# A change to a kernel

A Trainium2 kernel in raw Bass. Each change is traced through the code before it is run; then its result is given, and at the end why.

## The inputs

From the reference program:

~~~python
kernel_name = 'mk_flamingo_gated_d2_seqx_r8_8a2b3d'
~~~

The reference program's inputs, by name, type and shape:

~~~text
x: float32 [16, 64, 256]
ctx_1024: float32 [16, 64, 128]
mask_BxS2_bf1: bool [16, 64]
g_xattn: float32 [2]
g_ffn: float32 [2]
L0_xattn_Wq: float32 [256, 256]
L0_xattn_bq: float32 [256]
L0_xattn_Wk: float32 [128, 256]
L0_xattn_bk: float32 [256]
L0_xattn_Wv: float32 [128, 256]
L0_xattn_bv: float32 [256]
L0_xattn_Wkv_dca: float32 [128, 512]
L0_xattn_bkv_dca: float32 [512]
L0_xattn_qn_w: float32 [16]
L0_xattn_qn_b: float32 [16]
L0_xattn_kn_w: float32 [16]
L0_xattn_kn_b: float32 [16]
L0_xattn_kn_dca_w: float32 [16]
L0_xattn_kn_dca_b: float32 [16]
L0_xattn_Wo: float32 [256, 256]
L0_xattn_bo: float32 [256]
L0_ffn_gate_w: float32 [16, 256]
L0_ffn_Wg: float32 [16, 256, 64]
L0_ffn_Wu: float32 [16, 256, 64]
L0_ffn_Wd: float32 [16, 64, 256]
L0_ffn_sWg: float32 [256, 64]
L0_ffn_sWu: float32 [256, 64]
L0_ffn_sWd: float32 [64, 256]
L0_ffn_shared_gate_w: float32 [256, 1]
L1_xattn_Wq: float32 [256, 2048]
L1_xattn_Wk: float32 [128, 1024]
L1_xattn_Wv: float32 [128, 1024]
L1_xattn_Wo: float32 [2048, 256]
L1_ffn_lut: float32 [16]
L1_ffn_gate_idx: int32 [688, 256]
L1_ffn_up_idx: int32 [688, 256]
L1_ffn_down_idx: int32 [256, 688]
~~~

## The kernel

This version passes the check below. Parts that the changes do not touch are left out, as marked.

~~~python
from contextlib import ExitStack
import numpy as np
import concourse.bass as bass
from concourse import mybir
ALU = mybir.AluOpType
ACT = mybir.ActivationFunctionType
F32 = mybir.dt.float32
F32R = mybir.dt.float32r
BF16 = mybir.dt.bfloat16
I32 = mybir.dt.int32
U32 = mybir.dt.uint32
U8 = mybir.dt.uint8
AX = mybir.AxisListType.X
P = 128
B, S, D = 16, 64, 256
DV = 128
GROUPS = 4
TG = B * S // GROUPS
BG = TG // S
TILES = TG // P
# ... lines 21 to 26 left out
E, F, TOPK = 16, 64, 4
EC = E * F // P
NL = E + 2
H1, HD1, KV1 = 16, 128, 8
HALF = H1 // 2
PAIRS1 = HALF // 2
# ... lines 33 to 40 left out
MASKED = 1e30
NVEC = D + D
NVK = 2 * D
NCOL = 6
NWA = 2 * DC * D + 4 * D
NWC = DC * D + 2 * D
GB = 2 * DC * 4 * F + 2 * D
NWS = DC * 2 * F + D + DC * NL
GCW = HG * D + HG // 2 * 2 * DV + HG * D
NCONST = P + 2 + E
# ... lines 51 to 62 stand in the diff
    ctx = ExitStack()
    with ctx:
        def sb(name, shape, dt=F32):
            return ctx.enter_context(nc.sbuf_tensor(name, shape, dt))[:]
        def sem(name):
            return ctx.enter_context(nc.semaphore(name))
        def signals(phase, **per_group):
            return {k: Signal(sem(f"{phase}_{k}"), n) for k, n in per_group.items()}
        ps = ctx.enter_context(nc.psum_tensor("ps", [P, 8, 512], F32))[:]
        x = sb("x", [P, GROUPS * TILES, D])
        ctx_T = sb("ctx_T", [P, B * S])
        ctx_n = sb("ctx_n", [P, TILES, DV])
# ... lines 75 to 83 left out
        mask_rows = sb("mask_rows", [1, 2, TG], BF16)
# ... lines 85 to 92 left out
        xT_hi = sb("xT_hi", [P, DC, TG], F32R)
        xT_lo = sb("xT_lo", [P, DC, TG], F32R)
# ... lines 95 to 100 left out
        with nc.sbuf_tensor("workA", [P, 13248], F32) as early, \
                nc.sbuf_tensor("workAr", [P, 4 * TG + 2 * DC * TG], F32R) as early_r:
            workA, workAr = early[:], early_r[:]
        wM_hi = sb("wM_hi", [P, H1, D], F32R)
# ... lines 105 to 108 left out
        workr = sb("workr", [P, 8 * TG + NSEL], F32R)
# ... lines 110 to 148 left out
        waited = sem("waited")
        const_in, gates_in, x0_in, x_in, ctxT_in, vec_in, lut_in, mask_in = (
            sem(n) for n in ("const_in", "gates_in", "x0_in", "x_in", "ctxT_in", "vec_in", "lut_in", "mask_in"))
        wA1_in, wA2_in, wS_in, sel_in, setup_pool, setup_act, setup_dve, out_done = (
            sem(n) for n in ("wA1_in", "wA2_in", "wS_in", "sel_in", "setup_pool", "setup_act", "setup_dve", "out_done"))
        front = signals("front", stat=4, var_ready=1, rstd_ready=1, xn_ready=2, xT_done=1, hi_ready=1, lo_ready=1)
        A = signals("A", dve=4, act=1, ctx_hi=2, ctx_lo=2, kv_done=2, q_done=1, kv_ready=6, q_ready=1,
# ... lines 156 to 158 left out
                    o_done=1, o_biased=1, x_done=1, prep_hi=1, prep_lo=1)
        centred, wA_hi_ready, wA_lo_ready = sem("centred"), sem("wA_hi_ready"), sem("wA_lo_ready")
        A_prep_in = sem("A_prep_in")
        CH = EC + 1
        Bp = signals("B", dve=12, logits_done=1, shifted=1, exp_ready=1, gate_ready=1, comb_ready=2,
                     combT_done=1, combT_hi=1, combT_lo=1, gu_done=CH, tanh_ready=CH, h1=CH, h2=CH, bc_done=CH,
                     h3=CH, h_hi=CH, h_lo=CH, out_done=1, x_done=TILES, join_done=4, join_hi=4, join_lo=4)
        B_prep_in = sem("B_prep_in")
        C = signals("C", mask_ready=2, ctx_masked=TILES, cx_hi=1, cx_lo=1, q_done=2 * PAIRS1, q_ready=2 * PAIRS1,
                    scores_done=4, maxed=4, shifted=4, exp_ready=4, summed=4, recip_ready=4, probs_ready=4,
                    pT_done=4, pT_hi=4, pT_lo=4, z_done=2 * BG, z_hi=2 * BG, z_lo=2 * BG, out_done=2, x_done=2,
                    bits=4 * 3, level1=8 * 3, chosen=3 * 3, dec_hi=3, dec_lo=3)
# ... lines 171 to 176 stand in the diff
            for t in range(TILES):
                dve.wait_ge(*front["stat"].at(f, t + 1))
                dve.sem_inc(waited, 1)
                nc.vector.bn_aggr(mv[:, t, :], stats[:, t, :]).then_inc(*front["stat"].up())
            dve.wait_ge(*front["stat"].at(f, 4))
            nc.vector.tensor_scalar(ve, mv[:, :, 1], 1e-5, None, ALU.add).then_inc(*front["var_ready"].up())
        def front_norm(dve, f, g):
            dve.wait_ge(*front["rstd_ready"].at(f, 1))
            for t in range(TILES):
                nc.vector.tensor_scalar(xn[:, t, :], x[:, g * TILES + t, :], mv[:, t, 0:1], rstd[:, t:t + 1],
# ... lines 187 to 193 left out
        def turn(src, to):
            for c in range(DC):
                for t in range(TILES):
                    last = nc.tensor.transpose(ps[:, to, c * TG + t * P:c * TG + (t + 1) * P],
# ... lines 198 to 214 left out
        def mm3(out, l_hi, l_lo, r_hi, r_lo, start, stop, loose=False):
            for i, (l, r) in enumerate(((l_hi, r_hi), (l_hi, r_lo), (l_lo, r_hi))):
                last = nc.tensor.matmul(out, l, r, start=start and i == 0, stop=stop and i == 2)
            return last
# ... lines 219 to 231 left out
        kx = take(DC * BG * PAIRS0 * S).rearrange("p (k a n) -> p k a n", a=PAIRS0, n=S)
        qx = take(2 * DC * TG).rearrange("p (k h n) -> p k h n", h=2, n=S)
# ... lines 234 to 237 left out
        ctxm = [take_r(TG).rearrange("p (b n) -> p b n", b=BG) for _ in range(4)]
        aT_hi, aT_lo = (take_r(DC * TG).rearrange("p (c n) -> p c n", c=DC) for _ in range(2))
        def ctx_rows(g, lo, hi):
            return ctx_T[:, bass.ds(g * TG, TG)].rearrange("p (b n) -> p b n", b=BG)[:, :, lo:hi]
        def pe_A_kv(pe, n):
            pe.wait_ge(*A["ctx_hi"].at(n, 2))
            pe.wait_ge(*A["ctx_lo"].at(n, 2))
            for t in range(TILES):
                m = [c.rearrange("p b n -> p (b n)")[:, t * P:(t + 1) * P] for c in ctxm]
                mm3(ps[:, 4 + t, :], m[0], m[1], wkv_hi, wkv_lo, True, False)
                mm3(ps[:, 4 + t, :], m[2], m[3], wkvd_hi, wkvd_lo, False, True).then_inc(*A["kv_done"].up())
        def pe_A_q(pe, n):
            x_split(pe, n)
            for t in range(TILES):
                for c in range(DC):
                    last = mm3(ps[:, 6, t * D:(t + 1) * D], xT_hi[:, c, t * P:(t + 1) * P],
                               xT_lo[:, c, t * P:(t + 1) * P], wq_hi[:, c, :], wq_lo[:, c, :], c == 0, c == DC - 1)
            last.then_inc(*A["q_done"].up())
        def pe_A_turn(pe, n):
            pe.wait_ge(*A["scaled"].at(n, 1))
            for k in range(2):
                for c in range(DC):
                    for t in range(TILES):
                        last = nc.tensor.transpose(ps[:, 4 + k, c * TG + t * P:c * TG + (t + 1) * P],
                                                   qk4[:, t, k, c * P:(c + 1) * P], ident)
                last.then_inc(*A["qT_done"].up())
        def pe_A_scores(pe, n, t):
            pe.wait_ge(*A["kT_ready"].at(n, 2 * PAIRS0))
            pe.wait_ge(*A["qx_ready"].at(n, 2))
            for c in range(DC):
                o = ps[:, 2 * t + c, :].rearrange("p (a b n) -> p a b n", a=PAIRS0, b=2)
                for b in range(2):
                    k = c * BG + 2 * t + b
# ... lines 271 to 276 left out
        def act_A_square(act, n):
            act.wait_ge(*A["kv_ready"].at(n, 4))
            act.wait_ge(*A["q_ready"].at(n, 1))
# ... lines 280 to 304 left out
        def dve_A_q(dve, n):
            dve.wait_ge(*A["q_done"].at(n, 1))
            nc.vector.tensor_tensor(qk4[:, :, 0, :], ps[:, 6, :].rearrange("p (t n) -> p t n", t=TILES),
                                    bc_mid(bq, TILES), ALU.add).then_inc(*A["q_ready"].up())
# ... lines 309 to 358 left out
        def pe_A_out(pe, g):
            pe.wait_ge(*A["an_hi"].at(g, 1))
            pe.wait_ge(*A["an_lo"].at(g, 1))
            for t in range(TILES):
                for c in range(DC):
                    last = mm3(ps[:, 7, t * D:(t + 1) * D], aT_hi[:, c, t * P:(t + 1) * P],
# ... lines 365 to 409 left out
        def dve_A_add(dve, g):
# ... lines 411 to 415 left out
            nc.vector.scalar_tensor_tensor(out=xg, in0=an, scalar=tg[:, 0:1], in1=xg, op0=ALU.mult,
                                           op1=ALU.add).then_inc(*A["x_done"].up())
# ... lines 418 to 436 left out
        def pe_A(pe, g, more):
            n = g + 1
            if more:
                pe_A_kv(pe, n)
                pe_A_q(pe, n)
            pe_A_probs(pe, g, 0)
            if more:
                pe.wait_ge(*A["q_ready"].at(n, 1))
            pe_A_values(pe, g, 0)
            if more:
# ... lines 447 to 452 stand in the diff
                pe_A_scores(pe, n, 0)
            pe_A_turn_out(pe, g)
# ... lines 455 to 461 stand in the diff
            front_upper(act, 1, 7)
            act_A_square(act, 0)
            act_A_guess(act, 0)
            act.wait_ge(wS_in, 16)
            nc.scalar.copy(wS_hi, stage[:, GB:GB + NWS]).then_inc(setup_act, 1)
            act.wait_ge(sel_in, 16)
            nc.scalar.copy(sel.rearrange("p k n -> p (k n)"), stage[0:E + 1, 0:NSEL]).then_inc(setup_act, 1)
            act_A_qk(act, 0)
        def act_A(act, g, more):
# ... lines 471 to 474 left out
            act_A_exp(act, g, 0)
            if more:
                act_A_square(act, n)
                act_A_guess(act, n)
            act_A_exp(act, g, 1)
            act_A_probs(act, g, 0)
            if more:
                act_A_qk(act, n)
                front_upper(act, g + 2, 1)
# ... lines 484 to 490 stand in the diff
                    dve.wait_ge(*((wA1_in, 16), (vec_in, 16 * 6))[i])
                n = v.shape[1] // HD0
                h, mean = v.rearrange("p (h n) -> p h n", n=HD0), gsum[:, 0:n]
                nc.vector.tensor_reduce(mean, h, AX, ALU.add).then_inc(centred, 1)
                dve.wait_ge(centred, 3 * i + 1)
                nc.vector.tensor_scalar(mean, mean, 1.0 / HD0, None, ALU.mult).then_inc(centred, 1)
                dve.wait_ge(centred, 3 * i + 2)
                nc.vector.tensor_tensor(h, h, bc_last(mean, HD0), ALU.subtract).then_inc(centred, 1)
                dve.wait_ge(centred, 3 * i + 3)
# ... lines 500 to 532 left out
        def dve_A(dve, g, more):
# ... lines 534 to 553 left out
            if more:
                dve_A_values(dve, n)
            dve_A_add(dve, g)
            dve.wait_ge(*A["x_done"].at(g, 1))
        def pool_A_start(pool):
            front_pool(pool, 0)
            front_pool(pool, 1)
        def pool_A(pool, g, more):
            pool_A_prep(pool, g)
            pool_A_scale(pool, g, 0)
# ... lines 564 to 570 stand in the diff
            sp.sem_inc(waited, 1)
            sp.wait_ge(*A["prep_lo"].at(g, 1))
            sp.sem_inc(waited, 1)
        take = carver(work)
        lgs = take(TILES * NL).rearrange("p (t n) -> p t n", t=TILES)
        m8, ixf = (take(TILES * 8).rearrange("p (t n) -> p t n", t=TILES) for _ in range(2))
        ix = take(TILES * 8).bitcast(U32).rearrange("p (t n) -> p t n", t=TILES)
        ex, chosen, wsel = (take(TILES * E).rearrange("p (t n) -> p t n", t=TILES) for _ in range(3))
        comb = take(TILES * (E + 1)).rearrange("p (t n) -> p t n", t=TILES)
        eq = take(TILES * E * TOPK).rearrange("p (t n k) -> p t n k", t=TILES, k=TOPK)
        wsum, wrec, whalf, sgate = (take(TILES) for _ in range(4))
        th, h1, h2, h3 = ([take(TG) for _ in range(3)] for _ in range(4))
        take_r = carver(workr)
# ... lines 584 to 590 stand in the diff
        wvT = stage[:, HG * D + HG // 2 * DV:HG * D + HG * DV].rearrange("p (h n) -> p h n", h=HG // 2)
        wo1 = stage[:, HG * D + HG * DV:GCW].rearrange("p (h n) -> p h n", h=HG)
        JOIN = ((wM_hi, wM_lo), (wM_hi, wM_lo), (wN_hi, wN_lo), (wN_hi, wN_lo))
        def rows_B(k):
            return P if k < EC else F
        def gate_of(k):
            return ps[:, (3, 4, 1)[k % 3], 0:TG]
        def up_of(k):
            return ps[:, (3, 4, 1)[k % 3], TG:2 * TG]
        def up_B(k):
            return up_of(k) if k < EC else gate_of(k)[F:2 * F]
        def spread_of(k):
            return ps[:, (5, 2)[k % 2], 0:TG]
        def pe_B(pe, g):
            x_split(pe, 4 + g)
            for t in range(TILES):
                for c in range(DC):
                    last = mm3(logits[:, t * NL:(t + 1) * NL], xT_hi[:, c, t * P:(t + 1) * P],
# ... lines 609 to 616 stand in the diff
                        for c in range(DC):
                            last = mm3(o, w_hi[:, k // 2, c, col],
                                       w_lo[:, k // 2, c, col], xT_hi[:, c, :], xT_lo[:, c, :], c == 0, c == DC - 1)
                else:
                    for c in range(DC):
                        last = mm3(gate_of(k), sgu_hi[:, c, :], sgu_lo[:, c, :], xT_hi[:, c, :],
                                   xT_lo[:, c, :], c == 0, c == DC - 1)
                last.then_inc(*Bp["gu_done"].up())
            def spread(k):
                if k >= 2:
                    pe.wait_ge(*Bp["h3"].at(g, k - 1))
                o = spread_of(k)
                nc.tensor.matmul(o, sel[:, k, :], combT_hi, start=True, stop=False)
                nc.tensor.matmul(o, sel[:, k, :], combT_lo, start=False, stop=True).then_inc(*Bp["bc_done"].up())
            def down(k):
                pe.wait_ge(*Bp["h_hi"].at(g, k + 1))
                pe.wait_ge(*Bp["h_lo"].at(g, k + 1))
                n = rows_B(k)
                d_hi, d_lo = (ed_hi[:, k // 2, k % 2, :], ed_lo[:, k // 2, k % 2, :]) if k < EC else (sd_hi, sd_lo)
                for t in range(TILES):
                    last = mm3(ps[:, 6 + t, 0:D], h_hi[k % 3][0:n, t * P:(t + 1) * P],
                               h_lo[k % 3][0:n, t * P:(t + 1) * P], d_hi, d_lo, k == 0, k == EC)
                return last
# ... lines 640 to 645 stand in the diff
                    h = 2 * (r % 2) + i
                    for c in range(DC) if r < 2 else ():
                        last = nc.tensor.matmul(ps[:, 0, i * D + c * DV:i * D + (c + 1) * DV],
                                                wqT[:, h, c * P:(c + 1) * P], wkT[:, h // 2, :], start=True, stop=True)
                    if r >= 2:
                        last = nc.tensor.matmul(ps[:, 0, i * D:(i + 1) * D], wvT[:, h // 2, :],
                                                wo1[:, h, :], start=True, stop=True)
                last.then_inc(*Bp["join_done"].up())
            gate_up(0)
# ... lines 655 to 660 stand in the diff
            last.then_inc(*Bp["combT_done"].up())
            pe.wait_ge(*Bp["combT_hi"].at(g, 1))
            pe.wait_ge(*Bp["combT_lo"].at(g, 1))
            spread(0)
            spread(1)
            for k in range(3, EC + 1):
                gate_up(k)
                down(k - 3)
                spread(k - 1)
                if k in (3, 5, 7):
                    join(k // 2)
            down(EC - 2)
            spread(EC)
            pe.wait_ge(*Bp["join_lo"].at(g, 4))
# ... lines 675 to 681 stand in the diff
                n = rows_B(k)
                nc.scalar.activation(th[k % 3][0:n], gate_of(k)[0:n], ACT.Tanh,
                                     scale=0.5).then_inc(*Bp["tanh_ready"].up())
            def upper(k):
                act.wait_ge(*Bp["h3"].at(g, k + 1))
                n = rows_B(k)
                nc.scalar.copy(h_hi[k % 3][0:n], h3[k % 3][0:n]).then_inc(*Bp["h_hi"].up())
            def join(r):
                act.wait_ge(*Bp["join_done"].at(g, r + 1))
                w = JOIN[r][0][:, bass.ds(g * HG + 2 * (r % 2), 2), :]
# ... lines 692 to 697 left out
            join(0)
            tanh(2)
            act.wait_ge(*Bp["combT_done"].at(g, 1))
            nc.scalar.copy(combT_hi, combT).then_inc(*Bp["combT_hi"].up())
            upper(0)
            for k in range(3, EC + 1):
                tanh(k)
                upper(k - 2)
                if k in (3, 5, 7):
                    join(k // 2)
# ... lines 708 to 714 stand in the diff
                n = rows_B(k)
                dve.wait_ge(*Bp["tanh_ready"].at(g, k + 1))
                nc.vector.scalar_tensor_tensor(out=h1[k % 3][0:n], in0=th[k % 3][0:n], scalar=1.0,
                                               in1=gate_of(k)[0:n], op0=ALU.add,
                                               op1=ALU.mult).then_inc(*Bp["h1"].up())
                dve.wait_ge(*Bp["h1"].at(g, k + 1))
                nc.vector.tensor_tensor(h2[k % 3][0:n], h1[k % 3][0:n], up_B(k), ALU.mult).then_inc(*Bp["h2"].up())
            def weighted(k):
                n = rows_B(k)
                dve.wait_ge(*Bp["h2"].at(g, k + 1))
                dve.wait_ge(*Bp["bc_done"].at(g, k + 1))
                nc.vector.tensor_tensor(h3[k % 3][0:n], h2[k % 3][0:n], spread_of(k)[0:n],
                                        ALU.mult).then_inc(*Bp["h3"].up())
# ... lines 728 to 733 left out
            nc.vector.tensor_copy(lgs, logits.rearrange("p (t n) -> p t n", t=TILES)
                                  ).then_inc(*Bp["dve"].up())
            dve.wait_ge(*Bp["dve"].last(g))
            dve.sem_inc(waited, 1)
# ... lines 738 to 783 left out
            for t in range(TILES):
                xt = x[:, g * TILES + t, :]
                nc.vector.scalar_tensor_tensor(out=xt, in0=ps[:, 6 + t, 0:D], scalar=tg[:, 1:2], in1=xt,
                                               op0=ALU.mult, op1=ALU.add).then_inc(*Bp["x_done"].up())
            dve.wait_ge(*Bp["x_done"].at(g, TILES))
        def pool_B(pool, g):
            front_pool(pool, 5 + g)
            for k in range(EC + 1):
                n = rows_B(k)
# ... lines 793 to 799 stand in the diff
            sp.sem_inc(waited, 1)
            sp.wait_ge(*Bp["join_done"].at(g, 4))
            sp.sem_inc(waited, 1)
        take = carver(work)
        qt = take(PAIRS1 * 2 * TG).rearrange("p (j b h n) -> p j b h n", j=PAIRS1, b=BG, h=2)
        pC = take(2 * 512).rearrange("p (s k n) -> p s k n", s=2, k=8)
        mxC, smC, rcC = (take(4 * 8).rearrange("p (s n) -> p s n", s=4) for _ in range(3))
        bits = take(4 * RMAX).bitcast(I32).rearrange("p (b n) -> p b n", b=4)
        lev = take(8 * RMAX).rearrange("p (j n) -> p j n", j=8)
        take_r = carver(workr)
        pT_hi, pT_lo = (take_r(TILES * 512).rearrange("p (t n) -> p t n", t=TILES) for _ in range(2))
        cx_hi, cx_lo = (take_r(TILES * DV).rearrange("p (t n) -> p t n", t=TILES) for _ in range(2))
        z_hi, z_lo = (shared_r[:, i * HALF * TG:(i + 1) * HALF * TG].rearrange("p (h n) -> p h n", h=HALF)
# ... lines 813 to 818 stand in the diff
        ctx_g = stage[:, sum(ROUNDS):sum(ROUNDS) + TG]
        def decoded(w, g, r):
            if r < 2:
                return w[r][:, :, bass.ds(g * IG, IG)]
            return w[2][:, :, bass.ds(g * DG, DG)]
        def shape_r(v, r):
            return v.rearrange("p (c n) -> p c n", c=DC if r < 2 else FC)
        def pe_C(pe, g):
            x_split(pe, 8 + g)
            def queries(u):
                for j in range(PAIRS1):
                    n = u * PAIRS1 + j
                    if n >= 2:
                        pe.wait_ge(*C["q_ready"].at(g, n - 1))
# ... lines 833 to 839 stand in the diff
            def scores(u):
                if u == 0:
                    pe.wait_ge(*C["mask_ready"].at(g, 2))
                for s in range(2):
                    if u:
                        pe.wait_ge(*C["shifted"].at(g, s + 1))
                    nc.tensor.matmul(ps[:, 3 + s, :], ones_row, mask_rows.rearrange("p a n -> p (a n)"),
                                     start=True, stop=False)
                    pe.wait_ge(*C["q_ready"].at(g, u * PAIRS1 + 2 * s + 2))
                    for jj in range(2):
                        for b in range(BG):
                            k = jj * BG + b
# ... lines 852 to 855 left out
            def turn_probs(u, s):
                n = 2 * u + s
                pe.wait_ge(*C["probs_ready"].at(g, n + 1))
                if n >= 2:
                    pe.wait_ge(*C["pT_lo"].at(g, n - 1))
                for k in range(4):
                    last = nc.tensor.transpose(ps[:, TURNED[s], k * P:(k + 1) * P],
                                               pC[:, s, 2 * k:2 * k + 2, :].rearrange("p a b -> p (a b)"), ident)
                last.then_inc(*C["pT_done"].up())
# ... lines 865 to 871 stand in the diff
                        n = u * BG + 2 * t + b
                        if n >= 3:
                            pe.wait_ge(*C["z_lo"].at(g, n - 2))
                        r = slice(S * b, S * b + S)
                        mm3(z_of(n), cx_hi[r, t, :], cx_lo[r, t, :], pT_hi[r, t, :], pT_lo[r, t, :],
# ... lines 877 to 884 stand in the diff
                               z_lo[:, h, t * P:(t + 1) * P], wN_hi[:, hh, :], wN_lo[:, hh, :],
                               h == 0, h == HALF - 1)
                if t == TILES - 1:
                    last.then_inc(*C["out_done"].up())
            queries(0)
            scores(0)
            queries(1)
            turn_probs(0, 0)
            turn_probs(0, 1)
            scores(1)
            mix(0)
            output(0, 0)
            turn_probs(1, 0)
            turn_probs(1, 1)
            output(0, 1)
            front_pe(pe, 9 + g, 3)
# ... lines 901 to 907 stand in the diff
                    n = u * PAIRS1 + j
                    act.wait_ge(*C["q_done"].at(g, n + 1))
# ... lines 910 to 916 stand in the diff
                v = split_tokens(pC[:, s])
                nc.scalar.activation(v, v, ACT.Exp, scale=HD1 ** -0.5).then_inc(*C["exp_ready"].up())
            def upper_probs(u):
                for s in range(2):
                    act.wait_ge(*C["pT_done"].at(g, 2 * u + s + 1))
                    dst = pT_hi.rearrange("p t (j n) -> p t j n", j=PAIRS1)[:, :, 2 * s:2 * s + 2, :]
                    nc.scalar.copy(dst.rearrange("p t j n -> p j t n"),
                                   ps[:, TURNED[s], :].rearrange("p (j t n) -> p j t n", j=2, t=2)
                                   ).then_inc(*C["pT_hi"].up())
            def upper_z(u, k):
                act.wait_ge(*C["z_done"].at(g, u * BG + k + 1))
                if u and k == 0:
                    act.wait_ge(*C["out_done"].at(g, 1))
                nc.scalar.copy(z_hi[:, :, k * S:(k + 1) * S],
                               z_of(u * BG + k).rearrange("p (h n) -> p h n", h=HALF)).then_inc(*C["z_hi"].up())
# ... lines 932 to 941 left out
            act.wait_ge(*C["ctx_masked"].at(g, TILES))
            nc.scalar.copy(split_tokens(cx_hi), split_tokens(ctx_n)).then_inc(*C["cx_hi"].up())
            queries(0)
            level1(0)
            exps(0, 0)
            exps(0, 1)
            queries(1)
            upper_decoded(0)
            level1(1)
# ... lines 951 to 958 stand in the diff
            level1(2)
            upper_probs(1)
            front_upper(act, 9 + g, 3)
# ... lines 962 to 968 stand in the diff
                                    .broadcast_to([1, 2, TG]), -1.0, MASKED, ALU.add, ALU.mult
                                    ).then_inc(*C["mask_ready"].up())
            nc.vector.tensor_copy(ctx_g, ctx_T[:, bass.ds(g * TG, TG)]).then_inc(*C["mask_ready"].up())
            dve.wait_ge(C_nat_in, g * 16 + 16)
            for t in range(TILES):
                nc.vector.tensor_scalar(ctx_n[:, t, :], ctx_n[:, t, :], mask_n[:, bass.ds(g * TILES + t, 1)], None,
                                        ALU.mult).then_inc(*C["ctx_masked"].up())
            def shift(u, s):
                n = 2 * u + s
# ... lines 978 to 991 left out
            def lower_probs(u):
                for s in range(2):
                    dve.wait_ge(*C["pT_hi"].at(g, 2 * u + s + 1))
                    lo, hi = (v.rearrange("p t (j n) -> p t j n", j=PAIRS1)[:, :, 2 * s:2 * s + 2, :]
# ... lines 996 to 998 left out
            def lower_z(u, k):
                dve.wait_ge(*C["z_hi"].at(g, u * BG + k + 1))
                nc.vector.tensor_tensor(z_lo[:, :, k * S:(k + 1) * S],
                                        z_of(u * BG + k).rearrange("p (h n) -> p h n", h=HALF),
                                        z_hi[:, :, k * S:(k + 1) * S].bitcast(F32),
                                        ALU.subtract).then_inc(*C["z_lo"].up())
            def add(u):
                dve.wait_ge(*C["out_done"].at(g, u + 1))
                if u:
                    dve.wait_ge(*C["x_done"].at(g, 1))
                xg = x[:, bass.ds(g * TILES, TILES), :]
                nc.vector.scalar_tensor_tensor(out=xg, in0=ps[:, 2, :].rearrange("p (t n) -> p t n", t=TILES),
                                               scalar=tg[:, 2:3], in1=xg, op0=ALU.mult,
                                               op1=ALU.add).then_inc(*C["x_done"].up())
# ... lines 1013 to 1022 left out
            def choose(r):
                n = ROUNDS[r]
                dve.wait_ge(*C["level1"].at(g, 8 * r + 8))
                for i, step in enumerate((1, 2, 4)):
# ... lines 1027 to 1032 left out
                    dve.sem_inc(waited, 1)
                    nc.vector.copy_predicated(left, m, right).then_inc(*C["chosen"].up())
            take_bits(0)
            front_norm(dve, 9 + g, after(g))
            dve.wait_ge(*C["cx_hi"].at(g, 1))
            nc.vector.tensor_tensor(split_tokens(cx_lo), split_tokens(ctx_n), split_tokens(cx_hi).bitcast(F32),
                                    ALU.subtract).then_inc(*C["cx_lo"].up())
            shift(0, 0)
            shift(0, 1)
            sums(0, 0)
            sums(0, 1)
            choose(0)
            take_bits(1)
# ... lines 1046 to 1057 stand in the diff
            add(0)
            front_lower(dve, 9 + g, 3)
            for k in range(BG):
                lower_z(1, k)
            choose(2)
            add(1)
            dve.wait_ge(*C["x_done"].at(g, 2))
        def pool_C(pool, g):
            front_pool(pool, 9 + g)
            def scale(u):
# ... lines 1068 to 1072 left out
            def level1(r):
                n = ROUNDS[r]
                pool.wait_ge(*C["bits"].at(g, 4 * r + 1))
                if r:
                    pool.wait_ge(*C["dec_lo"].at(g, r))
                pool.sem_inc(waited, 1)
# ... lines 1079 to 1081 left out
            def lower(r):
                pool.wait_ge(*C["dec_hi"].at(g, r + 1))
                nc.gpsimd.tensor_tensor(decoded((fg_lo, fu_lo, fd_lo), g, r), shape_r(lev[:, 0, 0:ROUNDS[r]], r),
                                        decoded((fg_hi, fu_hi, fd_hi), g, r).bitcast(F32),
                                        ALU.subtract).then_inc(*C["dec_lo"].up())
            level1(0)
            scale(0)
            lower(0)
            level1(1)
            scale(1)
            lower(1)
# ... lines 1093 to 1099 stand in the diff
            sp.wait_ge(C_nat_in, g * 16 + 16)
            sp.sem_inc(waited, 1)
            sp.wait_ge(C_idx_in, g * 16 + 16)
            sp.sem_inc(waited, 1)
            sp.wait_ge(*C["cx_lo"].at(g, 1))
            sp.sem_inc(waited, 1)
            sp.wait_ge(*C["bits"].at(g, 4 * 3))
            sp.sem_inc(waited, 1)
        take = carver(work)
        fth, fh1, fh3 = ([take(TG) for _ in range(3)] for _ in range(3))
        take_r = carver(workr)
        fh_hi, fh_lo = ([take_r(TG) for _ in range(3)] for _ in range(2))
        def rows_D(k):
            return P if k < FC - 1 else FLAST
# ... lines 1114 to 1121 stand in the diff
                                   w_lo[:, c, k * P:(k + 1) * P], xT_hi[:, c, :], xT_lo[:, c, :], c == 0, c == DC - 1)
# ... lines 1123 to 1128 stand in the diff
                    last = mm3(ps[:, 6 + t, 0:D], fh_hi[k % 3][0:n, t * P:(t + 1) * P],
                               fh_lo[k % 3][0:n, t * P:(t + 1) * P], fd_hi[0:n, k, :], fd_lo[0:n, k, :],
                               k == 0, k == FC - 1)
                return last
            gate_up(0)
            gate_up(1)
            for k in range(2, FC):
                gate_up(k)
                down(k - 2)
            if more:
# ... lines 1139 to 1145 stand in the diff
                act.wait_ge(*Dp["gu_done"].at(g, k + 1))
                nc.scalar.activation(fth[k % 3][0:n], gate_of(k)[0:n], ACT.Tanh,
                                     scale=0.5).then_inc(*Dp["tanh_ready"].up())
            def upper(k):
                n = rows_D(k)
                act.wait_ge(*Dp["h3"].at(g, k + 1))
                nc.scalar.copy(fh_hi[k % 3][0:n], fh3[k % 3][0:n]).then_inc(*Dp["h_hi"].up())
            tanh(0)
            for k in range(1, FC):
                tanh(k)
                upper(k - 1)
# ... lines 1157 to 1163 stand in the diff
            for k in range(FC):
                n = rows_D(k)
                dve.wait_ge(*Dp["tanh_ready"].at(g, k + 1))
                nc.vector.scalar_tensor_tensor(out=fh1[k % 3][0:n], in0=fth[k % 3][0:n], scalar=1.0,
                                               in1=gate_of(k)[0:n], op0=ALU.add,
                                               op1=ALU.mult).then_inc(*Dp["h1"].up())
                dve.wait_ge(*Dp["h1"].at(g, k + 1))
                nc.vector.scalar_tensor_tensor(out=fh3[k % 3][0:n], in0=fh1[k % 3][0:n], scalar=0.5,
                                               in1=up_of(k)[0:n], op0=ALU.mult,
                                               op1=ALU.mult).then_inc(*Dp["h3"].up())
            if more:
                front_lower(dve, 13 + g, 0)
            dve.wait_ge(*Dp["out_done"].at(g, 1))
            for t in range(TILES):
                xt = x[:, g * TILES + t, :]
                nc.vector.scalar_tensor_tensor(out=xt, in0=ps[:, 6 + t, 0:D], scalar=tg[:, 3:4], in1=xt,
                                               op0=ALU.mult, op1=ALU.add).then_inc(*Dp["x_done"].up())
            dve.wait_ge(*Dp["x_done"].at(g, TILES))
        def pool_D(pool, g, more):
            if more:
                front_pool(pool, 13 + g)
            for k in range(FC):
                n = rows_D(k)
# ... lines 1187 to 1193 stand in the diff
                         x[:, bass.ds(g * TILES, TILES), :]).then_inc(out_done, 16)
        block = ctx.enter_context(nc.Block())
        @block.sync
        def _(sp):
            xr = a["x"].rearrange("t p n -> p t n")
            sp.dma_start(stage[:, 0:NWC], a["wA"][:, 0:NWC]).then_inc(wA1_in, 16)
            sp.dma_start(x[:, 0:TILES, :], xr[:, 0:TILES, :]).then_inc(x0_in, 16)
            sp.dma_start(stage[:, NWC:NWA], a["wA"][:, NWC:NWA]).then_inc(wA2_in, 16)
            sp.dma_start(const, a["const"]).then_inc(const_in, 16)
            sp.dma_start(ctx_T, a["ctx_T"]).then_inc(ctxT_in, 16)
# ... lines 1204 to 1224 left out
            with sp.Fori(0, GROUPS) as g:
                sp_D(sp, g)
            sp.wait_ge(out_done, 16 * GROUPS)
        @block.tensor
        def _(pe):
            pe.wait_ge(const_in, 16)
            pe.wait_ge(wA_lo_ready, 2)
            pe_A_start(pe)
            with pe.Fori(0, GROUPS - 1) as g:
                pe_A(pe, g, True)
# ... lines 1235 to 1245 stand in the diff
        @block.scalar
        def _(act):
            act.wait_ge(wA2_in, 16)
            nc.scalar.copy(wA_hi[:, NWC:], stage[:, NWC:NWA]).then_inc(wA_hi_ready, 1)
            act.wait_ge(centred, 6)
            nc.scalar.copy(wA_hi[:, 0:NWC], stage[:, 0:NWC]).then_inc(wA_hi_ready, 1)
            act.wait_ge(ctxT_in, 16)
            act.wait_ge(const_in, 16)
            act.wait_ge(setup_pool, 4)
            act_A_start(act)
            act.wait_ge(gates_in, 16)
            nc.scalar.activation(tg, gates, ACT.Tanh).then_inc(setup_act, 1)
# ... lines 1258 to 1273 stand in the diff
            dve_A(dve, GROUPS - 1, False)
            dve.wait_ge(const_in, 16)
            with dve.Fori(0, GROUPS) as g:
                dve_B(dve, g)
            pad = [w[:, :, INTER:FC * P].bitcast(F32) for w in (fg_hi, fg_lo, fu_hi, fu_lo)]
            for w in pad:
                nc.vector.memset(w, 0.0).then_inc(setup_dve, 1)
            with dve.Fori(0, GROUPS) as g:
                dve_C(dve, g)
            with dve.Fori(0, GROUPS - 1) as g:
                dve_D(dve, g, True)
            dve_D(dve, GROUPS - 1, False)
        @block.gpsimd
        def _(pool):
            nc.gpsimd.memset(expo, -0.5).then_inc(setup_pool, 1)
            nc.gpsimd.memset(workAr[:, 0:4 * TG].bitcast(F32), 0.0).then_inc(setup_pool, 1)
            nc.gpsimd.memset(kx.rearrange("p k a n -> p (k a n)"), 0.0).then_inc(setup_pool, 1)
            nc.gpsimd.memset(vz.rearrange("p t k b n -> p (t k b n)"), 0.0).then_inc(setup_pool, 1)
            pool.wait_ge(setup_pool, 4)
            pool_A_start(pool)
# ... lines 1294 to 1304 stand in the diff
        for name, phase, times in (("A", A, 2), ("B", Bp, 1), ("C", C, 1), ("D", Dp, 2)):
            for key, s in phase.items():
                assert s.n == times * s.per_group, (name, key, s.n, s.per_group)
def laid_out(i):
    f = {}
    f["x"] = i["x"].reshape(GROUPS * TILES, P, D)
    c = i["ctx_1024"].reshape(B * S, DV)
    f["ctx_T"] = c.T
    f["ctx_n"] = c.reshape(GROUPS * TILES, P, DV)
    def chunks(w):
# ... lines 1315 to 1318 left out
    wkv = np.stack([wkv.reshape(DV, 2, D), i["L0_xattn_Wkv_dca"].reshape(DV, 2, D)], axis=2).reshape(DV, -1)
# ... lines 1320 to 1337 left out
    k, v = (i[n].reshape(DV, GROUPS, HG // 2, HD1).transpose(1, 3, 2, 0).reshape(GROUPS, P, -1)
# ... lines 1339 to 1374 left out
~~~

## The check

Each version is built for the chip and then run in the instruction-level simulator with its race detector on. The run must end, and the outputs must be finite and agree with the reference within bounds. A version can fail by a data race, a semaphore race, a deadlock, NaN or inf, wrong values, a read of memory that it has not written, or a refusal by the build. The simulator fills memory that was never written with NaN and refuses most reads of bytes that still belong to an earlier tile.

## Change 1, to the kernel above

~~~diff
--- before.py
+++ after.py
@@ -51,12 +51,15 @@
 NSEL = (EC + 1) * P
 class Signal:
     def __init__(self, sem, per_group):
-        self.sem, self.per_group, self.n = sem, per_group, 0
+        self.sem, self.per_group, self.n, self.base = sem, per_group, 0, 0
+    def start_at(self, base):
+        self.base = base
+        return self.sem, base
     def up(self):
         self.n += 1
         return self.sem, 1
     def at(self, g, n):
-        return self.sem, g * self.per_group + n
+        return self.sem, g * self.per_group + (n + self.base)
     def last(self, g):
         return self.at(g, self.n)
 def build(nc, a):
@@ -171,6 +174,8 @@
         C_nat_in, C_idx_in = sem("C_nat_in"), sem("C_idx_in")
         Dp = signals("D", gu_done=FC, tanh_ready=FC, h1=FC, h3=FC, h_hi=FC, h_lo=FC, out_done=1,
                      x_done=TILES)
+        free_at_start = [s.start_at(n) for s, n in ((A["x_done"], 1), (Bp["x_done"], 1), (C["x_done"], 1),
+                                                    (Dp["x_done"], 1), (Bp["h2"], 3), (Dp["h3"], 3))]
         def front_stats(dve, f, g):
             for t in range(TILES):
                 nc.vector.bn_stats(stats[:, t, :], x[:, g * TILES + t, :]).then_inc(*front["stat"].up())
@@ -447,6 +452,7 @@
                 pe_A_turn(pe, n)
                 front_pe(pe, g + 2, 1)
             pe_A_probs(pe, g, 1)
+            pe.wait_ge(*A["x_done"].at(g, 0))
             pe_A_values(pe, g, 1)
             if more:
                 pe.wait_ge(*front["lo_ready"].at(g + 2, 1))
@@ -455,7 +461,6 @@
             if more:
                 pe_A_scores(pe, n, 1)
             pe_A_out(pe, g)
-            pe.wait_ge(*A["x_done"].at(g, 1))
         def act_A_start(act):
             act_A_ctx(act, 0)
             front_upper(act, 0, 7)
@@ -484,7 +489,6 @@
             act_A_probs(act, g, 1)
             act_A_an(act, g)
             act_A_upper(act, g)
-            act.wait_ge(*A["x_done"].at(g, 1))
         def dve_A_start(dve):
             for i, v in enumerate((stage[:, 0:NWC], bq, bkv[:, 0:D])):
                 if i < 2:
@@ -564,7 +568,6 @@
             if more:
                 front_pool(pool, g + 2)
             pool_A_scale(pool, g, 1)
-            pool.wait_ge(*A["x_done"].at(g, 1))
         def sp_A(sp, g):
             sp.dma_start(stage[:, 0:GB], a["wB"][bass.ds(g, 1)].rearrange("o p n -> p (o n)")).then_inc(A_prep_in, 16)
             sp.wait_ge(A_prep_in, g * 16 + 16)
@@ -584,7 +587,7 @@
         h_hi, h_lo = ([take_r(TG) for _ in range(3)] for _ in range(2))
         combT_hi, combT_lo = (take_r(TG)[0:E + 1] for _ in range(2))
         sel = take_r((EC + 1) * P)[0:E + 1].rearrange("p (k n) -> p k n", k=EC + 1)
-        logits = ps[:, 7, TG:TG + TILES * NL]
+        logits = ps[:, 0, 0:TILES * NL]
         combT = ps[0:E + 1, 6, TG:2 * TG]
         wqT, wkT = stage[:, 0:HG * D].rearrange("p (h n) -> p h n", h=HG), \
             stage[:, HG * D:HG * D + HG // 2 * DV].rearrange("p (h n) -> p h n", h=HG // 2)
@@ -609,8 +612,7 @@
                                xT_lo[:, c, t * P:(t + 1) * P], wr_hi[:, c, :], wr_lo[:, c, :], c == 0, c == DC - 1)
             last.then_inc(*Bp["logits_done"].up())
             def gate_up(k):
-                if k >= 3:
-                    pe.wait_ge(*Bp["h2"].at(g, k - 2))
+                pe.wait_ge(*Bp["h2"].at(g, k - 2))
                 if k < EC:
                     col = slice(k % 2 * P, k % 2 * P + P)
                     for o, w_hi, w_lo in ((gate_of(k), eg_hi, eg_lo), (up_of(k), eu_hi, eu_lo)):
@@ -640,6 +642,7 @@
             def join(r):
                 if r == 0:
                     pe.wait_ge(B_prep_in, g * 16 + 16)
+                    pe.wait_ge(*Bp["dve"].at(g, 1))
                 if r:
                     pe.wait_ge(*Bp["join_lo"].at(g, r))
                 for i in range(2):
@@ -655,6 +658,7 @@
             gate_up(1)
             join(0)
             gate_up(2)
+            pe.wait_ge(*Bp["x_done"].at(g, 0))
             pe.wait_ge(*Bp["comb_ready"].at(g, 2))
             for t in range(TILES):
                 last = nc.tensor.transpose(combT[:, t * P:(t + 1) * P], comb[:, t, :], ident)
@@ -675,7 +679,6 @@
             front_pe(pe, 5 + g, 0)
             down(EC - 1)
             down(EC).then_inc(*Bp["out_done"].up())
-            pe.wait_ge(*Bp["x_done"].at(g, TILES))
         def act_B(act, g):
             def tanh(k):
                 act.wait_ge(*Bp["gu_done"].at(g, k + 1))
@@ -708,7 +711,6 @@
             upper(EC - 1)
             front_upper(act, 5 + g, 0)
             upper(EC)
-            act.wait_ge(*Bp["x_done"].at(g, TILES))
         def dve_B(dve, g):
             front_stats(dve, 5 + g, after(g))
             def gated(k):
@@ -793,7 +795,6 @@
                 pool.wait_ge(*Bp["h_hi"].at(g, k + 1))
                 nc.gpsimd.tensor_tensor(h_lo[k % 3][0:n], h3[k % 3][0:n], h_hi[k % 3][0:n].bitcast(F32),
                                         ALU.subtract).then_inc(*Bp["h_lo"].up())
-            pool.wait_ge(*Bp["x_done"].at(g, TILES))
         def sp_B(sp, g):
             sp.dma_start(stage, a["wC"][bass.ds(g, 1)].rearrange("o p n -> p (o n)")).then_inc(B_prep_in, 16)
             sp.wait_ge(B_prep_in, g * 16 + 16)
@@ -813,6 +814,8 @@
                       for i in range(2))
         idx = stage[:, 0:sum(ROUNDS)].bitcast(I32)
         TURNED = (5, 0)
+        def q_of(n):
+            return ps[:, (1, 7)[n % 2], :]
         POOL_LEVEL1 = 5
         def z_of(n):
             return ps[:, (6, 7, 1)[n % 3], :]
@@ -833,7 +836,7 @@
                     for h in range(2):
                         hh = 2 * n + h
                         for c in range(DC):
-                            last = mm3(ps[:, 1 + n % 2, h * TG:(h + 1) * TG], wM_hi[:, hh, c * DV:(c + 1) * DV],
+                            last = mm3(q_of(n)[:, h * TG:(h + 1) * TG], wM_hi[:, hh, c * DV:(c + 1) * DV],
                                        wM_lo[:, hh, c * DV:(c + 1) * DV], xT_hi[:, c, :], xT_lo[:, c, :],
                                        c == 0, c == DC - 1)
                     last.then_inc(*C["q_done"].up())
@@ -865,7 +868,7 @@
             def mix(u):
                 if u == 0:
                     pe.wait_ge(*C["cx_lo"].at(g, 1))
-                    pe.wait_ge(*C["q_ready"].last(g))
+                    pe.wait_ge(*C["q_ready"].at(g, 2 * PAIRS1))
                 pe.wait_ge(*C["pT_lo"].at(g, 2 * u + 2))
                 for t in range(TILES):
                     for b in range(2):
@@ -877,8 +880,8 @@
                             True, True).then_inc(*C["z_done"].up())
             def output(u, t):
                 pe.wait_ge(*C["z_lo"].at(g, u * BG + 2 * t + 2))
-                if u and t == 0:
-                    pe.wait_ge(*C["x_done"].at(g, 1))
+                if t == 0:
+                    pe.wait_ge(*C["x_done"].at(g, u))
                 for h in range(HALF):
                     hh = u * HALF + h
                     last = mm3(ps[:, 2, t * D:(t + 1) * D], z_hi[:, h, t * P:(t + 1) * P],
@@ -901,7 +904,6 @@
             mix(1)
             output(1, 0)
             output(1, 1)
-            pe.wait_ge(*C["x_done"].at(g, 2))
         def act_C(act, g):
             def queries(u):
                 for j in range(PAIRS1):
@@ -910,7 +912,7 @@
                     if u:
                         act.wait_ge(*C["scores_done"].at(g, j // 2 + 1))
                     nc.scalar.copy(qt[:, j].rearrange("p b h n -> p h b n"),
-                                   ps[:, 1 + n % 2, :].rearrange("p (h b n) -> p h b n", h=2, b=BG)
+                                   q_of(n).rearrange("p (h b n) -> p h b n", h=2, b=BG)
                                    ).then_inc(*C["q_ready"].up())
             def exps(u, s):
                 act.wait_ge(*C["shifted"].at(g, 2 * u + s + 1))
@@ -951,8 +953,8 @@
             upper_probs(0)
             exps(1, 0)
             upper_z(0, 0)
+            exps(1, 1)
             upper_z(0, 1)
-            exps(1, 1)
             upper_z(0, 2)
             upper_z(0, 3)
             upper_decoded(1)
@@ -962,7 +964,6 @@
             for k in range(BG):
                 upper_z(1, k)
             upper_decoded(2)
-            act.wait_ge(*C["x_done"].at(g, 2))
         def dve_C(dve, g):
             front_stats(dve, 9 + g, after(g))
             nc.vector.tensor_scalar(mask_rows, mask_row8[:, bass.ds(g * TG, TG)].unsqueeze(1)
@@ -1046,12 +1047,10 @@
             lower_probs(0)
             shift(1, 0)
             shift(1, 1)
-            lower_z(0, 0)
-            lower_z(0, 1)
             sums(1, 0)
-            lower_z(0, 2)
             sums(1, 1)
-            lower_z(0, 3)
+            for k in range(BG):
+                lower_z(0, k)
             choose(1)
             take_bits(2)
             lower_probs(1)
@@ -1093,7 +1092,6 @@
             level1(2)
             lower(2)
             pool.wait_ge(*C["dec_lo"].at(g, 3))
-            pool.wait_ge(*C["x_done"].at(g, 2))
         def sp_C(sp, g):
             sp.dma_start(ctx_n, a["ctx_n"][bass.ds(g * TILES, TILES)].rearrange("t p n -> p t n")).then_inc(C_nat_in, 16)
             sp.dma_start(idx, a["idx"][bass.ds(g, 1)].rearrange("o p n -> p (o n)")).then_inc(C_idx_in, 16)
@@ -1114,8 +1112,7 @@
         def pe_D(pe, g, more):
             x_split(pe, 12 + g)
             def gate_up(k):
-                if k >= 3:
-                    pe.wait_ge(*Dp["h3"].at(g, k - 2))
+                pe.wait_ge(*Dp["h3"].at(g, k - 2))
                 for o, w_hi, w_lo in ((gate_of(k), fg_hi, fg_lo), (up_of(k), fu_hi, fu_lo)):
                     for c in range(DC):
                         last = mm3(o, w_hi[:, c, k * P:(k + 1) * P],
@@ -1123,6 +1120,8 @@
                 last.then_inc(*Dp["gu_done"].up())
             def down(k):
                 n = rows_D(k)
+                if k == 0:
+                    pe.wait_ge(*Dp["x_done"].at(g, 0))
                 pe.wait_ge(*Dp["h_hi"].at(g, k + 1))
                 pe.wait_ge(*Dp["h_lo"].at(g, k + 1))
                 for t in range(TILES):
@@ -1139,7 +1138,6 @@
                 front_pe(pe, 13 + g, 0)
             down(FC - 2)
             down(FC - 1).then_inc(*Dp["out_done"].up())
-            pe.wait_ge(*Dp["x_done"].at(g, TILES))
         def act_D(act, g, more):
             def tanh(k):
                 n = rows_D(k)
@@ -1157,7 +1155,6 @@
             upper(FC - 1)
             if more:
                 front_upper(act, 13 + g, 0)
-            act.wait_ge(*Dp["x_done"].at(g, TILES))
         def dve_D(dve, g, more):
             if more:
                 front_dve(dve, 13 + g, g + 1)
@@ -1187,7 +1184,6 @@
                 pool.wait_ge(*Dp["h_hi"].at(g, k + 1))
                 nc.gpsimd.tensor_tensor(fh_lo[k % 3][0:n], fh3[k % 3][0:n], fh_hi[k % 3][0:n].bitcast(F32),
                                         ALU.subtract).then_inc(*Dp["h_lo"].up())
-            pool.wait_ge(*Dp["x_done"].at(g, TILES))
         def sp_D(sp, g):
             sp.wait_ge(*Dp["x_done"].at(g, TILES))
             sp.dma_start(a["out"][bass.ds(g * TILES, TILES)].rearrange("t p n -> p t n"),
@@ -1235,11 +1231,14 @@
             pe_A(pe, GROUPS - 1, False)
             pe.wait_ge(setup_dve, 6)
             pe.wait_ge(setup_act, 2)
+            pe.wait_ge(*A["x_done"].at(GROUPS, 0))
             with pe.Fori(0, GROUPS) as g:
                 pe_B(pe, g)
+            pe.wait_ge(*Bp["x_done"].at(GROUPS, 0))
             with pe.Fori(0, GROUPS) as g:
                 pe_C(pe, g)
-            pe.wait_ge(*C["dec_lo"].last(GROUPS - 1))
+            pe.wait_ge(*C["dec_lo"].at(GROUPS, 0))
+            pe.wait_ge(*C["x_done"].at(GROUPS, 0))
             with pe.Fori(0, GROUPS - 1) as g:
                 pe_D(pe, g, True)
             pe_D(pe, GROUPS - 1, False)
@@ -1258,16 +1257,21 @@
             with act.Fori(0, GROUPS - 1) as g:
                 act_A(act, g, True)
             act_A(act, GROUPS - 1, False)
+            act.wait_ge(*A["x_done"].at(GROUPS, 0))
             with act.Fori(0, GROUPS) as g:
                 act_B(act, g)
             act.wait_ge(setup_dve, 6)
+            act.wait_ge(*Bp["x_done"].at(GROUPS, 0))
             with act.Fori(0, GROUPS) as g:
                 act_C(act, g)
+            act.wait_ge(*C["x_done"].at(GROUPS, 0))
             with act.Fori(0, GROUPS - 1) as g:
                 act_D(act, g, True)
             act_D(act, GROUPS - 1, False)
         @block.vector
         def _(dve):
+            for signal, n in free_at_start:
+                dve.sem_inc(signal, n)
             dve_A_start(dve)
             with dve.Fori(0, GROUPS - 1) as g:
                 dve_A(dve, g, True)
@@ -1294,11 +1298,14 @@
             with pool.Fori(0, GROUPS - 1) as g:
                 pool_A(pool, g, True)
             pool_A(pool, GROUPS - 1, False)
+            pool.wait_ge(*A["x_done"].at(GROUPS, 0))
             with pool.Fori(0, GROUPS) as g:
                 pool_B(pool, g)
             pool.wait_ge(setup_dve, 6)
+            pool.wait_ge(*Bp["x_done"].at(GROUPS, 0))
             with pool.Fori(0, GROUPS) as g:
                 pool_C(pool, g)
+            pool.wait_ge(*C["x_done"].at(GROUPS, 0))
             with pool.Fori(0, GROUPS - 1) as g:
                 pool_D(pool, g, True)
             pool_D(pool, GROUPS - 1, False)
~~~

### Trace

1. Inventory, in diff order.
 - `Signal` gains `base`, added by `at`. Six signals get one: 1 for the four `x_done`, 3 for B `h2` and D `h3`.
 - A: PE waits `x_done.at(g, 0)` before `pe_A_values(pe, g, 1)`. The closing `x_done` waits of PE, Act and Pool go.
 - B: `logits` moves from bank 7 to bank 0. `gate_up` always waits on `h2`. `join(0)` waits on `dve`. An `x_done` wait precedes the `combT` transposes. The closing waits go.
 - C: `q_of` uses banks 1 and 7 instead of 1 and 2. `mix` waits on `q_ready` 8 per group. `output` waits on `x_done.at(g, u)`. `exps(1, 1)` and `sums(1, 1)` move earlier. The closing waits go.
 - D: `gate_up` always waits on `h3`, and `down(0)` on `x_done`. The closing waits go.
 - Main blocks: waits between phases, and DVE `sem_inc` at the start.

2. Signal arithmetic. B `x_done` has `TILES` = 2 per group: `at(0, 0)` = 1, `at(2, 0)` = 5, `at(GROUPS, 0)` = 9. DVE adds 1 first and then 8, so 9 is the final value. A ends at 5, C at 9, D at 9. B `h2` starts at 3 and `CH` = 9, so `gate_up(0)` waits for 1, 10, 19 and 28. Every consumer uses `at` or `last`, which both add the base. The closing assert compares `s.n`, which the base leaves alone. Could two increments meet one wait? The initial ones stand ahead of all DVE work in DVE's stream, and DVE alone raises these six in the printed lines, so the order is fixed.

3. B gate banks. `gate_of` is (3, 4, 1)[k % 3]. `gate_up(0)` of group 1 waits for 10, that is 7 real `h2`: chunk 6, the last user of bank 3. `gate_up(1)` waits for chunk 7 (bank 4), `gate_up(2)` for chunk 8 (bank 1). Middle trip k = 5 waits `at(g, 3)`, chunk 2, bank 1. `h2` waits on `h1`, which waited on tanh, so all three readers of the bank are finished. `th[0]` is rewritten only after `gu_done`, hence after chunk 6's `h1`.

4. Bank 0 in B. Previous users are join 3 and the next front's transposes. PE passes `join_lo.at(g, 4)` before `front_pe(pe, 5 + g, 0)`, and `x_split` guards the next group's reads of xT, whose hi and lo copies are what read bank 0. Can join 0 then overwrite logits before DVE reads them? `join` waits `Bp["dve"].at(g, 1)`, and the printed copy into `lgs` is the increment immediately followed by `dve.wait_ge(*Bp["dve"].last(g))`. Lines 728 to 733 and 738 to 783 are left out; the printed lines show `lgs` as the copy. At 36 columns the region fits its bank.

5. Banks 6 and 7, 5 and 2 in B. `combT` in bank 6 comes after `x_done.at(g, 0)`, so DVE's previous output reads are over; `down` follows. `spread(0)` and `spread(1)` come after the same wait. The previous `x_done` needed `out_done`, which needed all `h_hi` and so all `h3` reads of banks 5 and 2. The new group's `h3` needs `bc_done`, so `h3`, `h_hi` and `h_lo` slots are not reused while Act, Pool or PE still read them. The Trainium skill states that matmuls start and complete in program order, which covers `h_hi` and `combT_hi`.

6. C queries. n = 0, 1 write banks 1 and 7 at the group's start. The earlier group's z used 6, 7, 1, 6, 7, 1, 6, 7; `output(1, 1)` waited `z_lo` 8, so every z read is over. n = 2 waits q_ready 1 and n = 7 waits 6, matching two alternating banks. z n = 1 (bank 7) and n = 2 (bank 1) could hit unread queries. `mix(0)` waits `q_ready.at(g, 8)`, which closes it. The old `last(g)` was evaluated in the PE block before Act's `up` calls, so it waited for zero in the group; the new form is stronger.

7. C output bank 2. Group 1, u = 0 waits for 3, that is real 2: both adds of group 0. u = 1 waits for 4. Bank 2 has lost its query use, and q reading bank 7 does not meet B's bank 7, since PE waits for B's 9 first. Banks 5 and 0: `mix(1)` waited `pT_lo` 4. Banks 3 and 4: `scores(0)` waits on `mask_ready`, issued by DVE after its own `x_done` wait.

8. C reordering: is there a cycle? DVE now needs `exp_ready` 4 before `lower_z(0, 0)`. Act reaches `exps(1, 1)` after `upper_z(0, 0)`, which needs z_done 1. PE's z 0 needs no z_lo; z 3 is the first that does. `shift(1, 1)` precedes the sums and needs scores 4, issued by PE before `mix(0)`. So Act finishes the exp, DVE passes, z_lo 1 arrives and z 3 goes. No cycle.

9. `lev` between groups, since Act no longer waits at the end. Pool's `lower(2)` reads `lev[:, 0]`. `POOL_LEVEL1 = 5` suggests that Pool fills 0 to 4 and Act the rest; the deciding lines 932 to 941 and 1079 to 1081 are left out. Pool keeps `dec_lo.at(g, 3)`. The removed `x_done` never implied Pool's `dec_lo`, so that pair gains no new freedom. `choose(2)` reads all level-1 output before the new group's `bits`. z_hi is rewritten only after a later `z_done`, which follows the output matmuls; qt likewise follows a new `q_done`.

10. D. `gate_up(0)` of group 1 waits `FC + 1`, real FC - 2: chunk FC - 3. This covers bank 3 and `fth[0]` exactly when FC is divisible by 3. FC's definition is left out, so nothing printed contradicts it. `down(0)` waits on `x_done.at(g, 0)` before touching banks 6 and 7. The `fh` slots follow new `h3`, issued after DVE's x_done wait.

11. A. The added wait guards the second values bank. In `pe_A` the `q_ready` wait before `pe_A_values(pe, g, 0)` fits a first values bank of 6, with bank 7 for the second, written by the output. Those bodies are left out. The wait for x_done of g - 1 depends on nothing later on PE, so it cannot hang.

12. Phase changes. `work` and `workr` are re-carved. PE, Act and Pool each wait for the finished A, B and C `x_done` before the next phase; DVE waits inside its bodies. PE also waits `dec_lo.at(GROUPS, 0)` = 12, all of it, before reading decoded weights.

13. Weighing. No printed line gives a fault. The riskiest new access is `gate_up(0)` overwriting its bank across groups: B is closed by `Bp["h2"].at(g, k - 2)` with `CH` = 9, and D rests on FC. The other, logits in bank 0, is closed by `Bp["dve"].at(g, 1)`. The forecast is a pass, with residual doubt about a race in the omitted A bodies or in D.

Verdict before the run: it passes the check (chance of passing: 82 in 100).

### Result

The version passed the check.

## Why change 1 passed

A near version deadlocked:

~~~text
DeadlockException: Deadlock detected!
simulate(): machine quiescent with 24 timeline(s) still parked — deadlock:
  core 0 I-116: parked on SemWait { wait: SyncWait { sync_type: semaphore, id: 181, ant_name: Some("B_join_done"), wait_mode: sem_ge_reg, wait_value: None, wait_reg: Some("SP_tmp_113") }, receive_overhead_ns: 0 }
  core 0 I-1600: parked on SemWait { wait: SyncWait { sync_type: semaphore, id: 176, ant_name: Some("B_h3"), wait_mode: sem_ge_reg, wait_value: None, wait_reg: Some("Activation_tmp_1571") }, receive_overhead_ns: 8 }
[cut]
~~~

From that version to this one (the hunks that bear on the fault; one other is left out):

~~~diff
--- before.py
+++ after.py
@@ -1232,12 +1232,12 @@
             pe.wait_ge(setup_dve, 6)
             pe.wait_ge(setup_act, 2)
-            pe.wait_ge(*A["x_done"].last(GROUPS - 1))
+            pe.wait_ge(*A["x_done"].at(GROUPS, 0))
             with pe.Fori(0, GROUPS) as g:
                 pe_B(pe, g)
-            pe.wait_ge(*Bp["x_done"].last(GROUPS - 1))
+            pe.wait_ge(*Bp["x_done"].at(GROUPS, 0))
             with pe.Fori(0, GROUPS) as g:
                 pe_C(pe, g)
-            pe.wait_ge(*C["dec_lo"].last(GROUPS - 1))
-            pe.wait_ge(*C["x_done"].last(GROUPS - 1))
+            pe.wait_ge(*C["dec_lo"].at(GROUPS, 0))
+            pe.wait_ge(*C["x_done"].at(GROUPS, 0))
             with pe.Fori(0, GROUPS - 1) as g:
                 pe_D(pe, g, True)
@@ -1258,12 +1258,12 @@
                 act_A(act, g, True)
             act_A(act, GROUPS - 1, False)
-            act.wait_ge(*A["x_done"].last(GROUPS - 1))
+            act.wait_ge(*A["x_done"].at(GROUPS, 0))
             with act.Fori(0, GROUPS) as g:
                 act_B(act, g)
             act.wait_ge(setup_dve, 6)
-            act.wait_ge(*Bp["x_done"].last(GROUPS - 1))
+            act.wait_ge(*Bp["x_done"].at(GROUPS, 0))
             with act.Fori(0, GROUPS) as g:
                 act_C(act, g)
-            act.wait_ge(*C["x_done"].last(GROUPS - 1))
+            act.wait_ge(*C["x_done"].at(GROUPS, 0))
             with act.Fori(0, GROUPS - 1) as g:
                 act_D(act, g, True)
@@ -1299,12 +1299,12 @@
                 pool_A(pool, g, True)
             pool_A(pool, GROUPS - 1, False)
-            pool.wait_ge(*A["x_done"].last(GROUPS - 1))
+            pool.wait_ge(*A["x_done"].at(GROUPS, 0))
             with pool.Fori(0, GROUPS) as g:
                 pool_B(pool, g)
             pool.wait_ge(setup_dve, 6)
-            pool.wait_ge(*Bp["x_done"].last(GROUPS - 1))
+            pool.wait_ge(*Bp["x_done"].at(GROUPS, 0))
             with pool.Fori(0, GROUPS) as g:
                 pool_C(pool, g)
-            pool.wait_ge(*C["x_done"].last(GROUPS - 1))
+            pool.wait_ge(*C["x_done"].at(GROUPS, 0))
             with pool.Fori(0, GROUPS - 1) as g:
                 pool_D(pool, g, True)
~~~

The easiest place to break was the handover from phase A to phase B. `A["x_done"]` has one increment per group plus the initial one, so it ends at 4 + 1 = 5. `at(GROUPS, 0)` gives 4 · 1 + (0 + 1) = 5 on every engine, whatever has been traced.

The near version used `last(GROUPS - 1)`, which reads `self.n` when the line is traced. The gpsimd block is traced after the vector block. By then `n` is 2, because `dve_A` is traced once in the loop and once as the tail; the closing assert's `times` of 2 confirms it. Pool therefore waited for 3 + (2 + 1) = 6 on a semaphore that stops at 5, and never entered `pool_B`. The printed message shows SP parked on `B_join_done` and Act on `B_h3`. Likely both are downstream of Pool, which owes `h_lo` and `front_pool`; Pool's own wait is not among the printed lines.

PE and Act are traced before DVE, with `n` = 0. There `last(GROUPS - 1)` gave 4, 7 and 7 instead of 5, 9 and 9, which is one group too weak. What that alone would do was not run.

Inside the phases, base 3 on `h2` makes `gate_up(0)` of group 1 wait for 10, that is chunk 6, the last user of its bank. The rule comes from the code.

On a chip. No chip run of this version is shown, and a pass in the simulator leaves that open.

The trace in hindsight. The forecast was right. Step 2 decided it: `at(GROUPS, 0)` equals the final count, 5 for A and 9 for B, C and D. Step 6 also had the mechanism behind the near version's fault, that `last` depends on what has been traced by then, but did not carry it to the Pool block, where it overshoots. One clause is false: step 13 says that D rests on `FC`. The last `down` of a group waits for `h_hi.at(g, FC)`, and Act raises that only after every `h3` of the group, so PE reaches the next group's `gate_up(0)` with all gate banks read, whatever `FC` is. Step 9 rested on left-out lines for who fills `lev`, step 10 weighed the `h3` wait alone and missed that earlier wait in `down`, and step 11 rested on a guess about the banks of `pe_A_values`; step 4 took the copy into `lgs` as the first `dve` increment. The pass shows no race reported in any of these on the simulated schedule, though it does not reveal `FC`.

To carry over. When waits at phase ends are rewritten around a counter that grows while the program is traced, compute each threshold per engine block from what has been traced by then, and compare it with the semaphore's final value: too high hangs, too low waits for an earlier group.
